# A change to a kernel

A Trainium2 kernel in raw Bass. Each change is traced through the code before it is run; then its result is given, and at the end why.

## The inputs

From the reference program:

~~~python
kernel_name = 'mk_perceiver_d2_seqx_r4_c3dc92'
~~~

The reference program's inputs, by name, type and shape:

~~~text
x: float32 [1, 128, 512]
ctx_2048: float32 [1, 12544, 512]
itok_BxS_0_1023: int32 [1, 128]
L0_xattn_W_kvc: float32 [512, 128]
L0_xattn_W_dq: float32 [512, 192]
L0_xattn_W_uq: float32 [192, 2048]
L0_xattn_W_qr: float32 [192, 1024]
L0_xattn_W_uk: float32 [128, 2048]
L0_xattn_W_kr: float32 [128, 64]
L0_xattn_W_uv: float32 [128, 2048]
L0_xattn_W_o: float32 [2048, 512]
L0_attn_proj_w: float32 [512, 512]
L0_attn_proj_b: float32 [512]
L0_attn_qkv_w: float32 [1536, 512]
L0_attn_qkv_b: float32 [1536]
L0_attn_attn_out_w: float32 [512, 512]
L0_attn_attn_out_b: float32 [512]
L0_attn_ln_g: float32 [512]
L0_attn_ln_b: float32 [512]
L0_attn_in_proj_w: float32 [2048, 512]
L0_attn_conv_w: float32 [1024, 4]
L0_attn_conv_b: float32 [1024]
L0_attn_x_proj_w: float32 [160, 1024]
L0_attn_dt_proj_w: float32 [1024, 128]
L0_attn_dt_proj_b: float32 [1024]
L0_attn_A_log: float32 [1024, 16]
L0_attn_D: float32 [1024]
L0_attn_out_proj_w: float32 [512, 1024]
L0_ffn_w1: float32 [1408, 512]
L0_ffn_w2: float32 [1408, 512]
L0_ffn_w3: float32 [512, 1408]
L1_xattn_wq: float32 [512, 512]
L1_xattn_bq: float32 [512]
L1_xattn_wkv: float32 [1024, 512]
L1_xattn_bkv: float32 [1024]
L1_xattn_wp: float32 [512, 512]
L1_xattn_bp: float32 [512]
L1_attn_wq_a: float32 [512, 384]
L1_attn_q_a_ln_w: float32 [384]
L1_attn_wq_b: float32 [384, 3072]
L1_attn_wkv_a: float32 [512, 192]
L1_attn_kv_a_ln_w: float32 [128]
L1_attn_wkv_b: float32 [128, 4096]
L1_attn_wo: float32 [2048, 512]
L1_ffn_router_w: float32 [32, 512]
L1_ffn_e_bias: float32 [32]
L1_ffn_W_gate: float32 [32, 512, 256]
L1_ffn_W_up: float32 [32, 512, 256]
L1_ffn_W_down: float32 [32, 256, 512]
L1_ffn_shared_gate: float32 [512, 512]
L1_ffn_shared_up: float32 [512, 512]
L1_ffn_shared_down: float32 [512, 512]
~~~

## The kernel

This version passes the check below. Parts that the changes do not touch are left out, as marked.

~~~python
from contextlib import ExitStack
import numpy as np
import concourse.bass as bass
from concourse import mybir
ALU = mybir.AluOpType
ACT = mybir.ActivationFunctionType
F32 = mybir.dt.float32
I32 = mybir.dt.int32
U32 = mybir.dt.uint32
F32R = mybir.dt.float32r
BF16 = mybir.dt.bfloat16
F16 = mybir.dt.float16
AX = mybir.AxisListType.X
P = 128
D = 512
KC = D // P
H = 16
LK = 12544
WIN = 9
TB = 8
NB = P // TB
WK = WIN * TB
# ... lines 23 to 26 left out
NS = 16
NE = 32
CAP = 5
# ... lines 30 to 51 left out
L1X_K = dict(h=(14336, 16384), l=(18432, 20480), qh=8192, ql=8704)
L1X_R = dict(kh=25344, kl=27392, vh=38528, vl=40576, ch=(29440, 31488), cl=(33536, 35584), mrow=24320, ones=24832,
# ... lines 54 to 66 stand in the diff
SLOTS = len(MOE_W["ring"])
GROUPS = 8
PER = 4
# ... lines 70 to 72 left out
        self.sem, self.names, self.n = sem, names, 0
        self.at = {name: i + 1 for i, name in enumerate(names)}
        assert len(self.at) == len(names)
    def done(self, name):
        assert self.names[self.n] == name, (self.names[self.n], name)
        self.n += 1
        return self.sem, 1
    def __getitem__(self, name):
        return self.sem, self.at[name]
PE_STEPS = [
    "xT0 q_latent0 q_nope0 q_rope0 q_abs0 g0 g1 g2 g3 g4 g5 g6 g7 g8 kc kr krT kb S0 PT0 oc oh0 y0",
# ... lines 84 to 106 stand in the diff
            return st.enter_context(nc.sbuf_tensor(name, shape, dt))
        def sem(name):
            return st.enter_context(nc.semaphore(name))
        big = sb("big", [P, BIG])
        base = nc.sbuf_base - 4 * BIG
        def half_tensor(name, off, *shape):
            return nc.alloc_sbuf_tensor_at(name, [P, *shape], F32R, offset=base + 4 * off)
# ... lines 114 to 123 left out
        key_l = [half_tensor(f"key_l_{k}", o, 4, KB) for k, o in enumerate(L1X_K["l"])]
        q_h = half_tensor("q_h", L1X_K["qh"], 4, P)
        q_l = half_tensor("q_l", L1X_K["ql"], 4, P)
# ... lines 127 to 132 stand in the diff
        cst = sb("cst", [P, 721])
        ones = sb("ones", [P, P])
        cols = sb("cols", [P, 204])
        sc = sb("sc", [P, 128])
        bn = sb("bn", [P, 6])
        var = sb("var", [P, 16])
        rstd = sb("rstd", [P, 16])
        mhalf = sb("mhalf", [P, 2])
        seg_i = sb("seg_i", [P, 1 + P], I32)
        idx = sb("idx", [P, WIN], U32)
        pk = st.enter_context(nc.psum_tensor("pk", [P, 8, 512], F32))
        ident = cst[:, 0:128]
        ropeT = cst[:, 128:256]
        before = cst[:, 256:384]
        causal = cst[:, 384:512]
        ropet = cst[:, 512:640]
        same = cst[:, 640:712]
        jrow = cst[:, 712:721]
        def R(off, *shape, rows=P):
            n = 1
            for s in shape:
                n *= s
            v = big[0:rows, off:off + n]
            if len(shape) == 1:
                return v
            names = "abcd"[:len(shape)]
            return v.rearrange(f"p ({' '.join(names)}) -> p {' '.join(names)}",
                               **dict(zip(names, shape)))
# ... lines 161 to 174 left out
        pe_s = Steps(sem("pe_steps"), PE_STEPS)
        act_s = Steps(sem("act_steps"), ACT_STEPS)
        dve_s = Steps(sem("dve_steps"), DVE_STEPS)
        dve_chain = sem("dve_chain")
        act_chain = sem("act_chain")
        var_ready = sem("var_ready")
        rstd_ready = sem("rstd_ready")
        consts_set = sem("consts_set")
        gathered = sem("gathered")
        gathered2 = sem("gathered2")
# ... lines 185 to 191 stand in the diff
        wv_split = sem("wv_split")
        wk_upper = sem("wk_upper_written")
# ... lines 194 to 249 left out
        def slot_gate_up(e):
            return R(MOE_W["ring"][e % SLOTS], KC, 512)
        def slot_down(e):
            return R(MOE_W["ring"][e % SLOTS] + GU, 2, 512)
        L = loads
        block = st.enter_context(nc.Block())
        @block.sync
        def _(sp):
            def load(dst, name, group):
                sp.dma_start(dst, A[name]).then_inc(L[group], 16)
# ... lines 260 to 320 left out
            sp.dma_start(R(w["rows"], 1024), A["rows4"].broadcast_to([P, 1024])).then_inc(L["l1x_wp"], 16)
# ... lines 322 to 355 left out
            sp.wait_ge(proj_done, PROJECTED)
            w = L1A_W
# ... lines 358 to 369 stand in the diff
                if b in (7, 9, 11, 13):
                    if b == 7:
                        sp.wait_ge(s_done, 4 * BLOCKS)
                        for odd in range(2):
                            sp.wait_ge(k_spilled[odd], 16 * ((BLOCKS + 1 - odd) // 2))
                            sp.wait_ge(v_spilled[odd], 16 * values_spilled_by(BLOCKS - 1 - (BLOCKS - 1 - odd) % 2))
# ... lines 376 to 416 stand in the diff
                    load_down(e)
            sp.wait_ge(*dve_s["x6"])
            sp.dma_start(out, xres[:, :]).then_inc(stored, 16)
            sp.wait_ge(stored, 16)
        @block.gpsimd
# ... lines 422 to 430 stand in the diff
            g2 = R(L0X_T["g2"], WIN, P)
# ... lines 432 to 469 left out
            for b in range(BLOCKS):
# ... lines 471 to 478 left out
                if b >= 1:
# ... lines 480 to 487 stand in the diff
            def turn(dst, src, n=P):
                return nc.tensor.transpose(dst, src, ident[0:n, 0:n])
            def turn_x(k, bank, src=xn, name=None):
                pe.wait_ge(*dve_s[f"xn{k}"])
                for c in range(KC):
                    m = turn(pk[:, bank, c * P:(c + 1) * P], src[:, c * P:(c + 1) * P])
                m.then_inc(*pe_s.done(f"xT{k}"))
            def project_T(bank, w, x, cols_, kcs, m0=0):
                for m_ in range(cols_):
                    for c in range(kcs):
                        m = mm(pk[:, bank + m_ // 4, (m_ % 4) * P:(m_ % 4 + 1) * P],
                               w[:, c, (m0 + m_) * P:(m0 + m_ + 1) * P], x[:, c, :],
                               start=(c == 0), stop=(c == kcs - 1))
                return m
            def project(bank, w, x, n, kcs, n0=0, start=True, stop=True):
                for c in range(kcs):
                    m = mm(pk[:, bank, 0:n], x[:, c, :], w[:, c, n0:n0 + n],
                           start=(start and c == 0), stop=(stop and c == kcs - 1),
                           skip_group_check=not (start and stop))
                return m
            def bank4(b, h, rows=P, n=P):
                return pk[0:rows, b + h // 4, (h % 4) * n:(h % 4 + 1) * n]
# ... lines 510 to 539 left out
            qc = R(w["dq"], 2, P, rows=96)
# ... lines 541 to 556 left out
            qn = R(t["qn"], H, P)
# ... lines 558 to 603 left out
            qa, qr, krT = R(t["qa"], NB, P), R(t["qr"], NB, P), R(t["krT"], WIN, P)
# ... lines 605 to 773 left out
            def scores(b, g):
# ... lines 775 to 780 left out
                for k, (q, x) in enumerate(((q_h, key_h), (q_l, key_h), (q_h, key_l))):
                    for j in range(4):
                        r = slice(32 * j, 32 * j + 32)
                        m = mm(pk[:, j, 0:n], q[r, g, :], x[b % 2][r, g, 0:n], start=(k == 0), stop=(k == 2),
                               skip_group_check=True)
                m.then_inc(s_done, 1)
            def turned_scores(T):
# ... lines 788 to 792 left out
                for j in range(4):
                    r = slice(32 * j, 32 * j + 32)
                    mm(pk[:, (4 * T + j) % 7, :], ones_r[r, :], neg_max_rows[r, :], start=True, stop=False,
                       skip_group_check=True)
# ... lines 797 to 802 left out
            def weigh(T):
# ... lines 804 to 807 left out
                for g in range(4):
                    for j in range(4):
                        h = 4 * g + j
                        m = mm(pk[32 * j:32 * j + 32, 7, g * P:(g + 1) * P], v_old[b % 2][:, kt, 32 * h:32 * h + 32],
                           p_T[T % 2][:, j, g * P:(g + 1) * P], start=(T == 0 and g == 0), stop=(T == NT - 1),
                           skip_group_check=True)
# ... lines 814 to 825 left out
            pe.wait_ge(*dve_s["xT4"])
            project_T(1, R(t["wqT"], KC, D), xT, 4, KC).then_inc(*pe_s.done("q4"))
            pe.wait_ge(*dve_s["q4"])
# ... lines 829 to 845 left out
            pe.wait_ge(*dve_s["xm4"])
# ... lines 847 to 849 left out
            m.then_inc(*pe_s.done("m4"))
            pe.wait_ge(*act_s["wpT4"])
            pe.wait_ge(*dve_s["m4"])
# ... lines 853 to 865 left out
            pe.wait_ge(*dve_s["o4"])
            for c in range(KC):
                m = turn(pk[:, 1, c * P:(c + 1) * P], xn[:, c * P:(c + 1) * P])
            m.then_inc(*pe_s.done("oT4"))
            pe.wait_ge(*dve_s["oT4"])
            project(2, R(w["wpT"], KC, D), xT, D, KC).then_inc(*pe_s.done("y4"))
            w, t = L1A_W, L1A_T
# ... lines 873 to 935 stand in the diff
                       R(t["g"], NE * CAP), start=True, stop=True)
            m.then_inc(*pe_s.done("xg6"))
            pe.wait_ge(*dve_s["gw6"])
# ... lines 939 to 960 stand in the diff
                pe.wait_ge(h_done, q + 1)
                for c in range(2):
                    m = turn(pk[:, 5, c * P:(c + 1) * P], hh[:, c, :])
                m.then_inc(hT_done, 1)
            def down(q):
                for j in range(PER):
                    e = PER * q + j
                    pe.wait_ge(down_in[e % SLOTS], 16 * (e // SLOTS + 1))
# ... lines 969 to 976 left out
            def combine(q):
                pe.wait_ge(y_copied, q + 1)
                mm(pk[:, 7, :], gwT[:, q, :], Y, start=False, stop=(q == GROUPS - 1),
# ... lines 980 to 991 stand in the diff
            def copy(dst, src):
                return nc.scalar.activation(dst, src, ACT.Copy)
            def two(name, off, bank, n=512, rows=P):
                act.wait_ge(*pe_s[name])
                return copy(R(off + 2 * n, 2, n, rows=rows), pk[0:rows, bank + 2:bank + 4, 0:n])
            t = L0X_T
            two("q_nope0", t["qn"], 2).then_inc(*act_s.done("qn0"))
            act.wait_ge(L["wv"], 16)
            copy(wv_h[:, :, :], R(FILL["raw_v"], KC, D)).then_inc(wv_upper, 1)
# ... lines 1001 to 1006 left out
            for j in (1, 3, 5, 7):
                act.wait_ge(*pe_s[f"g{j}"])
                copy(gT[:, j, :], pk[:, (6 + j) % 8, :]).then_inc(*act_s.done(f"g{j}"))
# ... lines 1010 to 1012 left out
            def fill_high(i):
                act.wait_ge(fill_loaded[i % 3], 16 * (i // 3 + 1))
                copy(fill_h[i % 3][:, :, :], fill_raw[i % 3]).then_inc(fill_upper, 1)
            def fill_take(i):
# ... lines 1017 to 1019 left out
                copy(fill_out[i % 3], pk[:, fill_bank(i), :]).then_inc(fill_copied, 1)
# ... lines 1021 to 1093 left out
            def decay(c, half):
                dA = R(t["dA"] + (c % 2) * 2048, NS, P)
                for s in range(8 * half, 8 * half + 8):
                    m = nc.scalar.activation(dA[:, s, :], dl[:, c, :], ACT.Exp,
                                             scale=cols[:, 76 + c * NS + s:77 + c * NS + s])
# ... lines 1099 to 1119 left out
            scale = float(32.0 ** -0.5)
            def ctx_high(b):
# ... lines 1122 to 1125 left out
                nc.scalar.activation(ctx_h[b % 2][:, 0:nt], ctx_raw[b % 2][:, 0:nt], ACT.Copy).then_inc(ctx_upper, 1)
            def take(b, what, g):
# ... lines 1128 to 1141 left out
                if what == "k":
                    act.wait_ge(proj_copied, i + 1)
                    copy(key_h[b % 2][:, g, 0:n], k_new[b % 2][:, g, 0:n]).then_inc(key_upper, 1)
            def weights(T):
# ... lines 1146 to 1150 left out
                nc.scalar.activation(p_T[T % 2][:, 0, :], pk[:, b0, :], ACT.Exp, scale=scale).then_inc(exp_done, 1)
# ... lines 1152 to 1160 left out
            act.wait_ge(*pe_s["wqT4"])
            copy(R(t["wqT"], 4, 512)[:, 2:4], pk[:, 2:4, :]).then_inc(*act_s.done("wqT4"))
# ... lines 1163 to 1169 left out
            copy(R(L1X_W["wpT"] + 1024, 2, 512), pk[:, 2:4, :]).then_inc(*act_s.done("wpT4"))
            for T in range(NT):
                weights(T)
# ... lines 1173 to 1202 stand in the diff
            for q in range(GROUPS):
                act.wait_ge(gu_done, q + 1)
                if q >= 1:
                    act.wait_ge(h_done, q)
                nc.scalar.activation(eg, pk[:, 3 + q % 2, 0:256], ACT.Silu).then_inc(eg_done, 1)
# ... lines 1208 to 1210 left out
                copy(hT, pk[:, 5, 0:256]).then_inc(hTc_done, 1)
        @block.vector
        def _(dve):
            V = nc.vector
            n_chain = [0]
            def link(ins):
                n_chain[0] += 1
                ins.then_inc(dve_chain, 1)
                dve.wait_ge(dve_chain, n_chain[0])
            def step(ins, name):
                ins.then_inc(*dve_s.done(name))
                dve.wait_ge(*dve_s[name])
            def two(name, off, bank, n=512, rows=P, key=None):
                dve.wait_ge(*pe_s[name])
                step(V.tensor_copy(R(off, 2, n, rows=rows), pk[0:rows, bank:bank + 2, 0:n]), key)
            def layernorm(n, src, dst, key):
# ... lines 1227 to 1229 left out
                V.tensor_scalar(var[:, n:n + 1], sc[:, k + 1:k + 2], 1e-5, None, ALU.add).then_inc(var_ready, 1)
                dve.wait_ge(rstd_ready, n + 1)
                ins = V.tensor_scalar(dst, src, sc[:, k:k + 1], rstd[:, n:n + 1], ALU.subtract, ALU.mult)
                step(ins, key) if key else link(ins)
            def copy_xT(k, bank):
                dve.wait_ge(*pe_s[f"xT{k}"])
                step(V.tensor_copy(xT[:, :, :].rearrange("p a b -> p (a b)"), pk[:, bank, :]), f"xT{k}")
            def bc(ap, *shape):
                return ap.broadcast_to(list(shape))
            w, t = L0X_W, L0X_T
            V.memset(ones[:, :], 1.0).then_inc(consts_set, 1)
# ... lines 1241 to 1261 left out
                m = V.tensor_copy(R(t["qa"], NB, H, TB)[:, :, 4 * b:4 * b + 4, :].rearrange("p b h t -> p h b t"),
                                  pk[:, 2 + b, :].rearrange("p (h b t) -> p h b t", h=4, b=NB))
# ... lines 1264 to 1323 left out
            def banks(b, n):
                return pk[:, b:b + n // 4, :].rearrange("p b (h t) -> p (b h) t", h=4)
# ... lines 1326 to 1352 left out
            step(V.tensor_copy(R(t["pT"], 2, 512), pk[:, 0:2, :]), "PT1")
# ... lines 1354 to 1412 left out
            for c in range(DC):
                dA, hs = R(t["dA"] + (c % 2) * 2048, NS, P), R(t["dB"][c % 3], NS, P)
# ... lines 1415 to 1465 left out
            dve.wait_ge(*pe_s["wqT4"])
# ... lines 1467 to 1470 left out
            dve.wait_ge(*pe_s["q4"])
# ... lines 1472 to 1476 left out
            step(V.tensor_tensor(q_l[:, :, :], qT, q_h[:, :, :].bitcast(F32), ALU.subtract), "q4s")
            for b in range(BLOCKS):
                for g in range(4):
                    dve.wait_ge(s_done, 4 * b + g + 1)
                    V.tensor_reduce(peak[:, b, 4 * g:4 * g + 4], pk[:, 0:4, 0:KEYS[b]], AX, ALU.max).then_inc(max_done, 1)
# ... lines 1482 to 1487 stand in the diff
            link(V.tensor_copy(neg_max_h[:, :], sc[:, 32:48]))
            link(V.tensor_tensor(sc[:, 48:64], sc[:, 32:48], neg_max_h[:, :].bitcast(F32), ALU.subtract))
            parts = xn[:, :].rearrange("p (g j r) -> p g j r", g=4, j=4)
            link(V.tensor_copy(parts[:, :, :, 0], sc[:, 32:48].rearrange("p (g j) -> p g j", g=4)))
            link(V.tensor_tensor(parts[:, :, :, 0], parts[:, :, :, 0], sc[:, 48:64].rearrange("p (g j) -> p g j", g=4), ALU.subtract))
            step(V.tensor_copy(parts[:, :, :, 1], sc[:, 48:64].rearrange("p (g j) -> p g j", g=4)), "xm4")
            dve.wait_ge(*pe_s["m4"])
            step(V.tensor_copy(neg_max_rows[:, :], pk[:, 4, :]), "m4")
# ... lines 1496 to 1506 left out
            heads = xn[:, :].rearrange("p (h d) -> p h d", h=H)
            link(V.tensor_tensor(heads, pk[:, 0, :].rearrange("p (h d) -> p h d", h=H), bc(sc[:, 16:32].unsqueeze(2), P, H, 32), ALU.mult))
            link(V.tensor_tensor(xn[:, :], xn[:, :], R(w["rows"], D), ALU.add))
            fake_quant([xn[:, :]], 32, "o4")
# ... lines 1511 to 1518 stand in the diff
            V.tensor_scalar(var[:, 5:6], sc[:, 9:10], 1e-5, None, ALU.add).then_inc(var_ready, 1)
# ... lines 1520 to 1564 stand in the diff
                link(V.tensor_reduce(sc[:, 32 + 8 * k:40 + 8 * k], p3[:, hs, :], AX, ALU.add))
# ... lines 1566 to 1580 stand in the diff
            score, selm, biased = R(sm, NE), R(sm + 64, NE), R(sm + 32, NE)
            msk8 = R(t["msk"], 8, 8)
            dve.wait_ge(*act_s["rt6"])
            dve.wait_ge(L["router"], 48)
            link(V.tensor_tensor(biased, score, R(w["eb"], NE), ALU.add))
# ... lines 1586 to 1615 left out
            step(V.tensor_tensor(selm, above, level, ALU.add), "sel6")
            wsel = R(sm + 256, NE)
            link(V.tensor_tensor(wsel, score, selm, ALU.mult))
            link(V.tensor_reduce(sc[:, 16:17], wsel, AX, ALU.add))
# ... lines 1620 to 1641 stand in the diff
            for q in range(GROUPS):
                dve.wait_ge(eg_done, q + 1)
# ... lines 1644 to 1649 stand in the diff
                V.tensor_copy(Y, pk[:, 6, :]).then_inc(y_copied, 1)
            dve.wait_ge(cb_done, GROUPS)
            step(V.tensor_tensor(xres[:, :], pk[:, 7, :], xres[:, :], ALU.add), "x6")
def _chunks(a, p=P):
    k, n = a.shape
    return np.ascontiguousarray(a.reshape(k // p, p, n).transpose(1, 0, 2)).reshape(p, -1)
def _swapped(a):
    return np.concatenate([a, a[..., 32:], a[..., :32]], axis=-1)
# ... lines 1658 to 1662 left out
def kernel(**inputs):
# ... lines 1664 to 1666 left out
    cc = np.concatenate
# ... lines 1668 to 1674 left out
    ropet = rope[:P]
# ... lines 1676 to 1681 stand in the diff
    a["qr"] = _chunks(_swapped(I[p + "qr"].reshape(192, H, 64)).reshape(192, -1), 96)
    a["uk"] = np.ascontiguousarray(I[p + "uk"].reshape(P, H, P).transpose(2, 1, 0)).reshape(P, -1)
# ... lines 1684 to 1709 left out
    a["rows4"] = cc([I[p + "bkv"][D:], I[p + "bp"]])[None]
    p = "L1_attn_"
# ... lines 1712 to 1718 stand in the diff
    a["kbv"] = np.ascontiguousarray(kb[:, :, P:]).reshape(P, -1)
    a["wo5"] = _chunks(I[p + "wo"])
# ... lines 1721 to 1739 left out
~~~

## The check

Each version is built for the chip and then run in the instruction-level simulator with its race detector on. The run must end, and the outputs must be finite and agree with the reference within bounds. A version can fail by a data race, a semaphore race, a deadlock, NaN or inf, wrong values, a read of memory that it has not written, or a refusal by the build. The simulator fills memory that was never written with NaN and refuses most reads of bytes that still belong to an earlier tile.

## Change 1, to the kernel above

~~~diff
--- before.py
+++ after.py
@@ -54,13 +54,13 @@
              mh=24960)
 FILL = dict(raw_v=40576, raw=(42624, 43136, 43648), h=(44160, 44672, 45184), l=(45696, 46208, 46720),
             out=(47232, 47744, 48256))
-L1A_W = dict(qbn=25344, qbp=31488, qa=37632, kva=39168, kbk=40192, kbv=44800, wo=0)
-L1A_T = dict(ql=23552, qlT=23936, ckv=24320, kT=24576, kpe=24832, sq=24960, qn=25344, kn=27392, p=29440,
-             qp=31488, v=33536, rows=47872)
-MOE_W = dict(su=31488, sg=44800, router=46848, eb=46976, sd=29440,
-             ring=(8192, 11264, 14336, 17408, 20480, 35584, 38656, 41728, 0, 3072))
-MOE_T = dict(xg=25344, big=33536, gw=33536, gwT=34560, sm=23552, g=23872, sgt=24032, eg=24544, hh=24800, hT=25056,
-             msk=47008, y=48096)
+L1A_W = dict(qbn=25344, qbp=31488, qa=34560, kva=36096, kbk=37120, kbv=39168, wo=0)
+L1A_T = dict(ql=23552, qlT=23936, ckv=24320, kT=24576, kpe=24960, kn=34560, mask=36608, qc=37120, qs=38144, qn=25344,
+             p=29440, v=27392, pT=25344, o=29440, rows=47872, ropes=48384, ident=48640)
+MOE_W = dict(su=39680, sg=37632, router=48384, eb=48512, sd=25344,
+             ring=(8192, 11264, 14336, 17408, 20480, 41728, 44800, 31488, 34560, 0, 3072, 28416, 38656))
+MOE_T = dict(xg=27392, big=48608, gw=6144, gwT=7168, sm=23552, g=23872, sgt=24032, eg=24544, hh=24800, hT=25056,
+             msk=48544, y=47872)
 BIG = 48768
 SLOT = 3072
 GU = 2048
@@ -84,23 +84,23 @@
     "xT1 h1 qk1 v1 gam0 S1 PT1 c1 ao1 gam1 xT2 u2 gam2 z2 dt2 bc2 dl2 B2 C2 ys0 ys1 ys2 ys3 ys4 ys5 ys6 ys7 y2",
     "xT3 x13 x23 y3",
     "wqT4 xT4 q4 wpT4 m4 oq4 den4 oT4 y4",
-    "xT5 ql5 ckv5 qlT5 kT5 qn5 qp5 kn5 S5 v5 PT5 o5 y5",
-    "xT6 rt6 sg6 su6 pos6 xg6 gt6 sd6"]
+    "xT5 ckv5 ql5 kT5 qlT5 kn5 qn5 qp5a qp5b S5a S5b v5 PT5a PT5b o5a o5b y5",
+    "xT6 rt6 sg6 pos6 xg6 gt6 su6 sd6"]
 ACT_STEPS = [
     "qn0 qa0 g1 g3 g5 g7 kb P0 PT0 oc oh0",
     "P1 wr0 wr1 z2 cs2 wt0 Bb2 y_exp2 eA2 wr2 dA0 dA1 dA2 dA3 dA4 dA5 dA6 dA7 wt1 wt2",
     "e3",
     "wqT4 wpT4 on4",
-    "qn5 kn5 v5 P5a P5b PT5 o5",
-    "xz6 rt6 sg6 gz6 xg6 gt6"]
+    "kn5 qn5 P5a P5b v5 PT5a o5a",
+    "z6 gz6 rt6 sg6 xg6 gt6"]
 DVE_STEPS = [
     "xn0 xT0 idx qc0 qn0 qr0 qa0 g0 g2 g4 g6 g8 kc kr krT kb sub0 P0 PT0 oc oh0 x1",
     "xn1 xT1 h1 wsum0 qk1 v1 gam0 sub1 P1 PT1 c1 wsum1 ao1 xn2 xT2 gam1 wsum2 wc0 gam2 u2 conv2 wc1 dtbc2 "
     "dlin2 sp2 Bb2 delta2 ud2 sc0 hc0 sc1 hc1 sc2 hc2 sc3 hc3 sc4 hc4 sc5 hc5 sc6 hc6 sc7 hc7 y2s y2 wc2 x2",
     "xn3 xT3 wq4 h3 x3",
-    "wqT4 xn4 xT4 q4 q4s wp4_0 wp4_1 wp4_2 wp4_3 xm4 m4 o4 oT4 x4",
-    "xn5 xT5 ql5 kpe5 kT5 qn5 qp5 kn5 sub5a sub5b v5 P5a P5b PT5 o5 x5",
-    "xn6 xT6 sel6 sg6 pick6 gw6 xg6 gt6 x6"]
+    "wqT4 xn4 xT4 q4 q4s wp4_0 wp4_1 wp4_2 wp4_3 xb4 xm4 m4 o4 oT4 x4",
+    "xn5 xT5 kpe5 kT5 ql5 qlT5 kn5 mask5 qn5 qp5a qp5b sub5a sub5b P5a P5b PT5b o5b x5",
+    "xn6 xT6 sel6 pick6 gw6 xg6 gt6 sg6 x6"]
 def build(nc, A, out):
     with ExitStack() as st:
         def sb(name, shape, dt=F32):
@@ -127,6 +127,8 @@
         neg_max_rows = half_tensor("neg_max_rows", r["mrow"], 512)
         ones_r = half_tensor("ones_r", r["ones"], P)
         neg_max_h = half_tensor("neg_max_h", r["mh"], H)
+        ident_r = half_tensor("ident_r", L1A_T["ident"], P)
+        mask_r = half_tensor("mask_r", L1A_T["mask"], 4, P)
         xres = sb("xres", [P, D])
         xn = sb("xn", [P, D])
         xT = sb("xT", [P, KC, P])
@@ -185,7 +187,7 @@
         loads = {n: sem("ld_" + n) for n in (
             "x cst seg l0x_a l0x_b l0x_c l0x_d l0x_o cols rows0 wv l0a_a l0a_b l0a_c l0a_d l0a_o w1 w2 w3 l1x_wq l1x_wp l1x_k "
             "ctx0 ctx1 l1a_q l1a_k l1a_o router shared shared_d").split()}
-        gate_up_in = [sem(f"ld_gate_up{s}") for s in range(SLOTS)]
+        gate_up_in = [[sem(f"ld_gate_up_{part}{s}") for s in range(SLOTS)] for part in "ab"]
         down_in = [sem(f"ld_down{s}") for s in range(SLOTS)]
         stored = sem("stored")
         wv_upper = sem("wv_upper_written")
@@ -358,12 +360,13 @@
             load(R(w["qa"], 1536), "qa5", "l1a_q")
             load(R(w["kva"], 1024), "kva", "l1a_q")
             load(R(w["qbn"], 6144), "qbn", "l1a_q")
-            load(R(w["qbp"], 6144), "qbp", "l1a_q")
+            load(R(w["qbp"], 3072), "qbp", "l1a_q")
             for b in range(2, BLOCKS):
                 fetch(b)
                 if b == 3:
                     sp.wait_ge(*dve_s["xm4"])
                     sp.dma_start(R(L1A_T["rows"], D), A["rows5"].broadcast_to([P, D])).then_inc(L["l1a_k"], 16)
+                    load(R(L1A_T["ropes"], 256), "ropes", "l1a_k")
                     load(R(w["kbk"], 2048), "kbk", "l1a_k")
                 if b == 5:
                     load(R(w["kbv"], 2048), "kbv", "l1a_k")
@@ -376,41 +379,45 @@
                     o = 2048 * ((b - 7) // 2)
                     sp.dma_start(R(w["wo"] + o, 2048), A["wo5"][:, o:o + 2048]).then_inc(L["l1a_o"], 16)
             moe = A["moe"]
-            def load_gate_up(e):
-                sp.dma_start(slot_gate_up(e), moe[e, :, 0:GU]).then_inc(gate_up_in[e % SLOTS], 16)
+            def load_gate_up(e, part):
+                cs = slice(2 * part, 2 * part + 2)
+                sp.dma_start(slot_gate_up(e)[:, cs, :], moe[e, :, 1024 * part:1024 * part + 1024].rearrange(
+                    "p (c n) -> p c n", c=2)).then_inc(gate_up_in[part][e % SLOTS], 16)
             def load_down(e):
                 sp.dma_start(slot_down(e), moe[e, :, GU:SLOT]).then_inc(down_in[e % SLOTS], 16)
+            def load_expert(e):
+                load_gate_up(e, 0)
+                load_gate_up(e, 1)
+                load_down(e)
             sp.wait_ge(*dve_s["x4"])
-            for e in range(5):
-                load_gate_up(e)
-                load_down(e)
-            sp.wait_ge(*pe_s["qp5"])
-            load_gate_up(5)
-            load_down(5)
+            for e in range(7):
+                load_expert(e)
+            sp.wait_ge(*pe_s["qp5b"])
+            load_expert(7)
             w = MOE_W
-            sp.wait_ge(*pe_s["kn5"])
-            for e in (6, 7):
-                load_gate_up(e)
-                load_down(e)
-            sp.wait_ge(*pe_s["S5"])
-            load(R(w["su"], 2048), "suw", "shared")
+            sp.wait_ge(*pe_s["S5b"])
+            load_expert(8)
             sp.wait_ge(*pe_s["v5"])
             load(R(w["router"], 128), "router", "router")
             sp.dma_start(R(w["eb"], NE), A["ebias"].broadcast_to([P, NE])).then_inc(L["router"], 16)
             sp.dma_start(R(MOE_T["msk"], 64), A["moec"].broadcast_to([P, 64])).then_inc(L["router"], 16)
             load(R(w["sg"], 2048), "sgw", "shared")
-            sp.wait_ge(*pe_s["PT5"])
+            load(R(w["su"], 2048), "suw", "shared")
+            sp.wait_ge(*pe_s["o5b"])
             load(R(w["sd"], 2048), "sdw", "shared_d")
             sp.wait_ge(*pe_s["y5"])
-            for e in (8, 9):
-                load_gate_up(e)
-                load_down(e)
+            for e in (9, 10, 11):
+                load_expert(e)
             for q in range(GROUPS):
                 freed = [e for e in range(PER * q + SLOTS, PER * q + SLOTS + PER) if e < NE]
                 if freed:
                     sp.wait_ge(gu_done, q + 1)
-                for e in freed:
-                    load_gate_up(e)
+                for part in range(2):
+                    for e in freed:
+                        load_gate_up(e, part)
+                if q == 0:
+                    sp.wait_ge(*pe_s["su6"])
+                    load_expert(12)
                 if freed:
                     sp.wait_ge(dn_done, q + 1)
                 for e in freed:
@@ -422,9 +429,9 @@
         def _(pool):
             nc.gpsimd.memset(mhalf[:, :], -0.5).then_inc(consts_set, 1)
             pool.wait_ge(consts_set, 2)
-            def inverse_root(n, c, k=1):
+            def inverse_root(n, c):
                 pool.wait_ge(var_ready, n + 1)
-                nc.gpsimd.tensor_tensor(rstd[:, c:c + k], var[:, c:c + k], mhalf[:, 0:k], ALU.pow).then_inc(rstd_ready, 1)
+                nc.gpsimd.tensor_tensor(rstd[:, c:c + 1], var[:, c:c + 1], mhalf[:, 0:1], ALU.pow).then_inc(rstd_ready, 1)
             inverse_root(0, 0)
             pool.wait_ge(*dve_s["idx"])
             g = R(L0X_T["g"], WIN, D)
@@ -480,8 +487,9 @@
                     key_low_parts(b - 1)
             key_low_parts(BLOCKS - 1)
             inverse_root(5, 5)
-            inverse_root(6, 6, 2)
-            inverse_root(7, 8)
+            inverse_root(6, 6)
+            inverse_root(7, 7)
+            inverse_root(8, 8)
         @block.tensor
         def _(pe):
             mm = nc.tensor.matmul
@@ -873,63 +881,88 @@
             turn_x(5, 0)
             pe.wait_ge(*dve_s["xT5"])
             pe.wait_ge(L["l1a_q"], 64)
+            project(2, R(w["kva"], KC, 256), xT, 256, KC).then_inc(*pe_s.done("ckv5"))
             project(1, R(w["qa"], KC, 384), xT, 384, KC).then_inc(*pe_s.done("ql5"))
-            project(2, R(w["kva"], KC, 256), xT, 256, KC).then_inc(*pe_s.done("ckv5"))
+            pe.wait_ge(*dve_s["kpe5"])
+            turn(pk[:, 3, 0:P], R(t["ckv"], P))
+            for c in range(2):
+                m = turn(pk[:, 3, (1 + c) * P:(2 + c) * P], R(t["kpe"], 2, P)[:, c, :])
+            m.then_inc(*pe_s.done("kT5"))
+            pe.wait_ge(L["l1a_k"], 64)
+            pe.wait_ge(*dve_s["kT5"])
+            ckT, qlT = R(t["kT"], 3, P), R(t["qlT"], 3, P)
+            kbk = R(w["kbk"], 1, 2048)
+            project_T(4, kbk, ckT, 8, 1)
             pe.wait_ge(*dve_s["ql5"])
-            ql = R(t["ql"], 3, P)
             for c in range(3):
-                m = turn(pk[:, 3, c * P:(c + 1) * P], ql[:, c, :])
+                m = turn(pk[:, 2, c * P:(c + 1) * P], R(t["ql"], 3, P)[:, c, :])
             m.then_inc(*pe_s.done("qlT5"))
-            pe.wait_ge(*dve_s["kpe5"])
-            turn(pk[:, 4, 0:P], R(t["ckv"], P))
-            turn(pk[:, 4, P:2 * P], R(t["kpe"], P)).then_inc(*pe_s.done("kT5"))
-            pe.wait_ge(*dve_s["kT5"])
-            qlT = R(t["qlT"], 3, P)
+            project_T(6, kbk, ckT, 8, 1, m0=8).then_inc(*pe_s.done("kn5"))
+            pe.wait_ge(*dve_s["qlT5"])
             project_T(0, R(w["qbn"], 3, 2048), qlT, H, 3).then_inc(*pe_s.done("qn5"))
-            project_T(4, R(w["qbp"], 3, 2048), qlT, H, 3).then_inc(*pe_s.done("qp5"))
+            pe.wait_ge(*dve_s["kn5"])
+            wqp = R(w["qbp"], 3, 1024)
+            project_T(4, wqp, qlT, 4, 3).then_inc(*pe_s.done("qp5a"))
+            project_T(5, wqp, qlT, 4, 3, m0=4).then_inc(*pe_s.done("qp5b"))
+            def place(h):
+                return 8 * (h // 8) + 4 * (h % 2) + (h % 8) // 2
+            qn, kn, qc5, qs5 = R(t["qn"], H, P), R(t["kn"], H, P), R(t["qc"], 8, P), R(t["qs"], 8, P)
             pe.wait_ge(*dve_s["qn5"])
             pe.wait_ge(*act_s["qn5"])
-            ckT = R(t["kT"], 2, P)
-            pe.wait_ge(L["l1a_k"], 48)
-            project_T(0, R(w["kbk"], 1, 2048), ckT, H, 1).then_inc(*pe_s.done("kn5"))
-            pe.wait_ge(*dve_s["kn5"])
             pe.wait_ge(*act_s["kn5"])
-            qn, qp, kn = R(t["qn"], H, P), R(t["qp"], H, P), R(t["kn"], H, P)
-            for h in range(H):
-                mm(bank4(0, h), qn[:, h, :], kn[:, h, :], start=True, stop=False)
-                m = mm(bank4(0, h), qp[:, h, :], ckT[:, 1, :], start=False, stop=True)
-            m.then_inc(*pe_s.done("S5"))
+            pe.wait_ge(*dve_s["mask5"])
+            for k, half in enumerate("ab"):
+                heads = range(8 * k, 8 * k + 8)
+                for b in range(2):
+                    if k:
+                        pe.wait_ge(*dve_s["qp5b"])
+                    mm(pk[:, 2 + 2 * k + b, :], ident_r[:, :], mask_r[:, :, :], start=True, stop=False, skip_group_check=True)
+                for h in heads:
+                    mm(bank4(2, place(h)), qn[:, h, :], kn[:, h, :], start=False, stop=False, skip_group_check=True)
+                pe.wait_ge(*dve_s["qp5" + half])
+                for q_part, c in ((qc5, 1), (qs5, 2)):
+                    for h in heads:
+                        r = slice(64 * (h % 2), 64 * (h % 2) + 64)
+                        m = mm(bank4(2, place(h)), q_part[r, h // 2, :], ckT[r, c, :], start=False, stop=(c == 2),
+                               skip_group_check=True)
+                m.then_inc(*pe_s.done("S5" + half))
             for b in range(4):
-                m = mm(pk[:, 4 + b, :], ckT[:, 0, :], R(w["kbv"], 2048)[:, b * 512:(b + 1) * 512], start=True, stop=True)
+                m = mm(pk[:, (6 + b) % 8, :], ckT[:, 0, :], R(w["kbv"], 2048)[:, b * 512:(b + 1) * 512], start=True, stop=True)
             m.then_inc(*pe_s.done("v5"))
-            pe.wait_ge(*dve_s["v5"])
+            pr = R(t["p"], H, P)
+            for k, half in enumerate("ab"):
+                pe.wait_ge(*dve_s["P5" + half])
+                for i in range(8 * k, 8 * k + 8):
+                    m = turn(bank4(2, i), pr[:, i, :])
+                m.then_inc(*pe_s.done("PT5" + half))
+            v, pT = R(t["v"], H, P), R(t["pT"], H, P)
             pe.wait_ge(*act_s["v5"])
-            pr = R(t["p"], H, P)
-            for h in range(H):
-                if h % 8 == 0:
-                    pe.wait_ge(*dve_s["P5a" if h == 0 else "P5b"])
-                m = turn(bank4(4, h), pr[:, h, :])
-            m.then_inc(*pe_s.done("PT5"))
-            pe.wait_ge(*dve_s["PT5"])
-            pe.wait_ge(*act_s["PT5"])
-            v, pT = R(t["v"], H, P), R(t["kn"], H, P)
-            for h in range(H):
-                m = mm(bank4(0, h), v[:, h, :], pT[:, h, :], start=True, stop=True)
-            m.then_inc(*pe_s.done("o5"))
-            pe.wait_ge(*dve_s["o5"])
-            pe.wait_ge(*act_s["o5"])
+            pe.wait_ge(*act_s["PT5a"])
+            by_place = sorted(range(H), key=place)
+            for i, h in enumerate(by_place):
+                if i == 8:
+                    pe.wait_ge(*dve_s["PT5b"])
+                m = mm(pk[:, (6 + i // 4) % 8, (i % 4) * P:(i % 4 + 1) * P], v[:, h, :], pT[:, i, :], start=True, stop=True)
+                if i % 8 == 7:
+                    m.then_inc(*pe_s.done("o5" + "ab"[i // 8]))
+            wo, o5 = R(w["wo"], H, D), R(t["o"], H, P)
+            pe.wait_ge(*act_s["o5a"])
             pe.wait_ge(L["l1a_o"], 64)
-            project(4, R(w["wo"], H, D), R(t["qn"], H, P), D, H).then_inc(*pe_s.done("y5"))
+            for i, h in enumerate(by_place):
+                if i == 8:
+                    pe.wait_ge(*dve_s["o5b"])
+                m = mm(pk[:, 2, :], o5[:, i, :], wo[:, h, :], start=(i == 0), stop=(i == H - 1))
+            m.then_inc(*pe_s.done("y5"))
             w, t = MOE_W, MOE_T
             turn_x(6, 0)
             pe.wait_ge(*dve_s["xT6"])
             pe.wait_ge(L["router"], 48)
             project(1, R(w["router"], KC, NE), xT, NE, KC).then_inc(*pe_s.done("rt6"))
             pe.wait_ge(L["shared"], 32)
-            project_T(3, R(w["sg"], KC, D), xT, 4, KC).then_inc(*pe_s.done("sg6"))
-            project_T(4, R(w["su"], KC, D), xT, 4, KC).then_inc(*pe_s.done("su6"))
+            project_T(2, R(w["sg"], KC, D), xT, 4, KC).then_inc(*pe_s.done("sg6"))
+            pe.wait_ge(*act_s["rt6"])
             pe.wait_ge(*dve_s["sel6"])
-            mm(pk[:, 2, 0:NE], before, R(t["sm"] + 64, NE), start=True, stop=True).then_inc(*pe_s.done("pos6"))
+            mm(pk[:, 1, NE:2 * NE], before, R(t["sm"] + 64, NE), start=True, stop=True).then_inc(*pe_s.done("pos6"))
             pe.wait_ge(*dve_s["pick6"])
             for c in range(KC):
                 m = mm(pk[:, 5 + c // 2, (c % 2) * NE * CAP:(c % 2 + 1) * NE * CAP], xn[:, c * P:(c + 1) * P],
@@ -939,22 +972,20 @@
             for q in range(GROUPS):
                 m = turn(pk[:, q // 4, (q % 4) * P:(q % 4 + 1) * P], R(t["gw"], GROUPS, P)[:, q, :])
             m.then_inc(*pe_s.done("gt6"))
-            pe.wait_ge(*dve_s["sg6"])
-            pe.wait_ge(L["shared_d"], 16)
-            project(7, R(w["sd"], KC, D), R(t["sgt"], KC, P), D, KC, stop=False).then_inc(*pe_s.done("sd6"))
-            xg = R(t["xg"], KC, NE, 32)
+            xg = R(t["xg"], KC, NE, CAP)
             gwT = R(t["gwT"], GROUPS, P)
             hh, hT, Y = R(t["hh"], 2, P), R(t["hT"], 2, P), R(t["y"], D)
             def gate_up(q):
-                for j in range(PER):
-                    e = PER * q + j
-                    pe.wait_ge(gate_up_in[e % SLOTS], 16 * (e // SLOTS + 1))
                 if q >= 2:
                     pe.wait_ge(h_done, q - 1)
                 for c in range(KC):
+                    if c % 2 == 0:
+                        for j in range(PER):
+                            e = PER * q + j
+                            pe.wait_ge(gate_up_in[c // 2][e % SLOTS], 16 * (e // SLOTS + 1))
                     for j in range(PER):
                         e = PER * q + j
-                        m = mm(pk[32 * j:32 * j + 32, 3 + q % 2, :], xg[:, c, e, :], slot_gate_up(e)[:, c, :],
+                        m = mm(pk[32 * j:32 * j + CAP, 3 + q % 2, :], xg[:, c, e, :], slot_gate_up(e)[:, c, :],
                                start=(c == 0), stop=(c == KC - 1), skip_group_check=True)
                 m.then_inc(gu_done, 1)
             def turn_h(q):
@@ -980,12 +1011,19 @@
                    skip_group_check=True).then_inc(cb_done, 1)
             pe.wait_ge(*dve_s["xg6"])
             pe.wait_ge(*act_s["xg6"])
-            pe.wait_ge(*dve_s["gt6"])
-            pe.wait_ge(*act_s["gt6"])
+            pe.wait_ge(*act_s["z6"])
             for q in range(GROUPS):
                 gate_up(q)
+                if q == 0:
+                    project_T(7, R(w["su"], KC, D), xT, 4, KC).then_inc(*pe_s.done("su6"))
                 turn_h(q)
                 down(q)
+                if q == 0:
+                    pe.wait_ge(*dve_s["sg6"])
+                    pe.wait_ge(L["shared_d"], 16)
+                    project(7, R(w["sd"], KC, D), R(t["sgt"], KC, P), D, KC, stop=False).then_inc(*pe_s.done("sd6"))
+                    pe.wait_ge(*dve_s["gt6"])
+                    pe.wait_ge(*act_s["gt6"])
                 combine(q)
         @block.scalar
         def _(act):
@@ -1173,30 +1211,32 @@
             act.wait_ge(pv_done, NT)
             copy(R(L1X_T["oT"], 512), pk[:, 7, :]).then_inc(*act_s.done("on4"))
             t = L1A_T
+            two("kn5", t["kn"], 4).then_inc(*act_s.done("kn5"))
             two("qn5", t["qn"], 0).then_inc(*act_s.done("qn5"))
-            two("kn5", t["kn"], 0).then_inc(*act_s.done("kn5"))
-            two("v5", t["v"], 4).then_inc(*act_s.done("v5"))
             for k, half in enumerate("ab"):
                 act.wait_ge(*dve_s["sub5" + half])
                 p5 = R(t["p"] + 1024 * k, 1024)
                 nc.scalar.activation(p5, p5, ACT.Exp, scale=float(192.0 ** -0.5)).then_inc(*act_s.done("P5" + half))
-            two("PT5", t["kn"], 4).then_inc(*act_s.done("PT5"))
-            two("o5", t["qn"], 0).then_inc(*act_s.done("o5"))
+            act.wait_ge(*pe_s["v5"])
+            copy(R(t["v"], 2, 512), pk[:, 6:8, :])
+            copy(R(t["v"] + 1024, 2, 512), pk[:, 0:2, :]).then_inc(*act_s.done("v5"))
+            act.wait_ge(*pe_s["PT5a"])
+            copy(R(t["pT"], 2, 512), pk[:, 2:4, :]).then_inc(*act_s.done("PT5a"))
+            act.wait_ge(*pe_s["o5a"])
+            copy(R(t["o"], 2, 512), pk[:, 6:8, :]).then_inc(*act_s.done("o5a"))
             t = MOE_T
+            act.wait_ge(*dve_s["PT5b"])
+            nc.scalar.activation(pk[:, 3:5, :], ones[:, 0:1].unsqueeze(2).broadcast_to([P, 2, 512]), ACT.Copy,
+                                 scale=0.0).then_inc(*act_s.done("z6"))
             act.wait_ge(*dve_s["x5"])
-            nc.scalar.activation(R(t["xg"], 4096), ones[:, 0:1].broadcast_to([P, 4096]), ACT.Copy,
-                                 scale=0.0).then_inc(*act_s.done("xz6"))
+            nc.scalar.activation(R(t["gw"], 1024), ones[:, 0:1].broadcast_to([P, 1024]), ACT.Copy,
+                                 scale=0.0).then_inc(*act_s.done("gz6"))
             act.wait_ge(*pe_s["rt6"])
             nc.scalar.activation(R(t["sm"], NE), pk[:, 1, 0:NE], ACT.Sigmoid).then_inc(*act_s.done("rt6"))
             act.wait_ge(*pe_s["sg6"])
-            nc.scalar.activation(R(t["sgt"], 512), pk[:, 3, :], ACT.Silu).then_inc(*act_s.done("sg6"))
-            act.wait_ge(*dve_s["sel6"])
-            nc.scalar.activation(R(t["gw"], 1024), ones[:, 0:1].broadcast_to([P, 1024]), ACT.Copy,
-                                 scale=0.0).then_inc(*act_s.done("gz6"))
+            nc.scalar.activation(R(t["sgt"], 512), pk[:, 2, :], ACT.Silu).then_inc(*act_s.done("sg6"))
             act.wait_ge(*pe_s["xg6"])
-            act.wait_ge(*act_s["xz6"])
-            copy(R(t["xg"], KC, NE, 32)[:, 2:4, :, 0:CAP],
-                 pk[:, 6, 0:2 * NE * CAP].rearrange("p (c e s) -> p c e s", c=2, e=NE)).then_inc(*act_s.done("xg6"))
+            copy(R(t["xg"] + 320, 320), pk[:, 6, 0:320]).then_inc(*act_s.done("xg6"))
             act.wait_ge(*pe_s["gt6"])
             copy(R(t["gwT"] + 512, 512), pk[:, 1, :]).then_inc(*act_s.done("gt6"))
             eg, hT = R(t["eg"], 256), R(t["hT"], 256)
@@ -1482,6 +1522,8 @@
                 if 2 <= b < 2 + KC:
                     dve.wait_ge(L["l1x_wp"], 32)
                     fake_quant([wp[:, b - 2, :]], 64, f"wp4_{b - 2}")
+                if b == 2 + KC:
+                    step(V.tensor_tensor(xres[:, :], xres[:, :], R(w["rows"] + D, D), ALU.add), "xb4")
             dve.wait_ge(max_done, 4 * BLOCKS)
             link(V.tensor_reduce(sc[:, 16:32], peak.rearrange("p b h -> p h b"), AX, ALU.max))
             link(V.tensor_scalar(sc[:, 32:48], sc[:, 16:32], -1.0, None, ALU.mult))
@@ -1511,8 +1553,7 @@
             dve.wait_ge(*pe_s["oT4"])
             step(V.tensor_copy(xT[:, :, :].rearrange("p a b -> p (a b)"), pk[:, 1, :]), "oT4")
             dve.wait_ge(*pe_s["y4"])
-            link(V.tensor_tensor(xres[:, :], pk[:, 2, :], xres[:, :], ALU.add))
-            step(V.tensor_tensor(xres[:, :], xres[:, :], R(w["rows"] + D, D), ALU.add), "x4")
+            step(V.tensor_tensor(xres[:, :], pk[:, 2, :], xres[:, :], ALU.add), "x4")
             w, t = L1A_W, L1A_T
             link(V.bn_stats(bn[:, :], xres[:, :]))
             link(V.bn_aggr(sc[:, 8:10], bn[:, :]))
@@ -1520,45 +1561,53 @@
             dve.wait_ge(rstd_ready, 6)
             step(V.tensor_scalar(xn[:, :], xres[:, :], sc[:, 8:9], rstd[:, 5:6], ALU.subtract, ALU.mult), "xn5")
             copy_xT(5, 0)
-            dve.wait_ge(L["l1a_k"], 48)
-            ql, ckv = R(t["ql"], 384), R(t["ckv"], 256)
+            dve.wait_ge(L["l1a_k"], 64)
+            ql, ckv = R(t["ql"], 384), R(t["ckv"], P)
+            k4 = R(t["kpe"], 2, 2, 64)
+            turned = xn[:, 0:P]
+            def mean_square(n, src, c, key=None):
+                link(V.bn_stats(bn[:, :], src))
+                link(V.bn_aggr(sc[:, c:c + 2], bn[:, :]))
+                link(V.scalar_tensor_tensor(out=sc[:, c + 2:c + 3], in0=sc[:, c:c + 1], scalar=sc[:, c:c + 1],
+                                            in1=sc[:, c + 1:c + 2], op0=ALU.mult, op1=ALU.add))
+                V.tensor_scalar(var[:, n:n + 1], sc[:, c + 2:c + 3], 1e-6, None, ALU.add).then_inc(var_ready, 1)
+            dve.wait_ge(*pe_s["ckv5"])
+            mean_square(6, pk[:, 2, 0:P], 8)
+            link(V.tensor_tensor(turned, pk[:, 2, P:2 * P], ropet, ALU.mult))
+            for i in range(2):
+                V.tensor_tensor(k4[:, 0, i, :], turned[:, 0:64], turned[:, 64:128], ALU.add)
+                V.tensor_tensor(k4[:, 1, i, 0:32], turned[:, 32:64], turned[:, 96:128], ALU.add)
+                m = V.tensor_tensor(k4[:, 1, i, 32:64], turned[:, 0:32], turned[:, 64:96], ALU.add)
+            link(m)
+            dve.wait_ge(rstd_ready, 7)
+            step(V.scalar_tensor_tensor(out=ckv, in0=pk[:, 2, 0:P], scalar=rstd[:, 6:7], in1=R(t["rows"] + 384, P),
+                                        op0=ALU.mult, op1=ALU.mult), "kpe5")
             dve.wait_ge(*pe_s["ql5"])
-            link(V.tensor_copy(ql, pk[:, 1, 0:384]))
-            dve.wait_ge(*pe_s["ckv5"])
-            link(V.tensor_copy(ckv, pk[:, 2, 0:256]))
-            scr = R(t["sq"], 384)
-            link(V.tensor_tensor(scr, ql, ql, ALU.mult))
-            link(V.tensor_reduce(sc[:, 12:13], scr, AX, ALU.add))
-            link(V.tensor_scalar(var[:, 6:7], sc[:, 12:13], 1.0 / 384, 1e-6, ALU.mult, ALU.add))
-            link(V.tensor_tensor(scr[:, 0:P], ckv[:, 0:P], ckv[:, 0:P], ALU.mult))
-            link(V.tensor_reduce(sc[:, 13:14], scr[:, 0:P], AX, ALU.add))
-            V.tensor_scalar(var[:, 7:8], sc[:, 13:14], 1.0 / 128, 1e-6, ALU.mult, ALU.add).then_inc(var_ready, 1)
-            dve.wait_ge(rstd_ready, 7)
-            step(V.scalar_tensor_tensor(out=ql, in0=ql, scalar=rstd[:, 6:7], in1=R(t["rows"], 384), op0=ALU.mult, op1=ALU.mult), "ql5")
-            link(V.scalar_tensor_tensor(out=ckv[:, 0:P], in0=ckv[:, 0:P], scalar=rstd[:, 7:8], in1=R(t["rows"] + 384, P), op0=ALU.mult, op1=ALU.mult))
-            link(V.tensor_tensor(ckv[:, P:2 * P], ckv[:, P:2 * P], ropet, ALU.mult))
-            c2 = R(t["ckv"] + P, 2, 64)
-            step(V.tensor_tensor(R(t["kpe"], 2, 64), bc(c2[:, 0:1, :], P, 2, 64), bc(c2[:, 1:2, :], P, 2, 64), ALU.add), "kpe5")
+            mean_square(7, pk[:, 1, 0:384], 11)
+            dve.wait_ge(*pe_s["kT5"])
+            step(V.tensor_copy(R(t["kT"], 384), pk[:, 3, 0:384]), "kT5")
+            dve.wait_ge(rstd_ready, 8)
+            step(V.scalar_tensor_tensor(out=ql, in0=pk[:, 1, 0:384], scalar=rstd[:, 7:8], in1=R(t["rows"], 384),
+                                        op0=ALU.mult, op1=ALU.mult), "ql5")
             dve.wait_ge(*pe_s["qlT5"])
-            link(V.tensor_copy(R(t["qlT"], 384), pk[:, 3, 0:384]))
-            dve.wait_ge(*pe_s["kT5"])
-            step(V.tensor_copy(R(t["kT"], 256), pk[:, 4, 0:256]), "kT5")
+            step(V.tensor_copy(R(t["qlT"], 384), pk[:, 2, 0:384]), "qlT5")
+            two("kn5", t["kn"], 4, key="kn5")
+            link(V.tensor_copy(ident_r[:, :], ident))
+            step(V.tensor_scalar(mask_r[:, :, :], bc(causal.unsqueeze(1), P, 4, P), -1.0, 1.0e30, ALU.add, ALU.mult), "mask5")
             two("qn5", t["qn"], 0, key="qn5")
-            dve.wait_ge(*pe_s["qp5"])
-            step(V.tensor_tensor(R(t["qp"], H, P), pk[:, 4:8, :].rearrange("p b (h t) -> p (b h) t", h=4),
-                                 bc(ropeT.unsqueeze(1), P, H, P), ALU.mult), "qp5")
-            two("kn5", t["kn"], 0, key="kn5")
-            link(V.tensor_scalar(xn[:, 0:P], causal, -1.0, 3.0e38, ALU.add, ALU.mult))
+            for k, half in enumerate("ab"):
+                dve.wait_ge(*pe_s["qp5" + half])
+                src = pk[:, 4 + k, :].rearrange("p (m t) -> p m t", m=4)
+                for part, c in (("qc", 0), ("qs", 1)):
+                    m = V.tensor_tensor(R(t[part] + 512 * k, 4, P), src, bc(R(t["ropes"] + P * c, P).unsqueeze(1), P, 4, P), ALU.mult)
+                step(m, "qp5" + half)
             p3 = R(t["p"], H, P)
-            dve.wait_ge(*pe_s["S5"])
-            sps = pk[:, 0:4, :].rearrange("p b (h t) -> p (b h) t", h=4)
-            link(V.tensor_tensor(p3, sps, bc(xn[:, 0:P].unsqueeze(1), P, H, P), ALU.add))
-            link(V.tensor_reduce(sc[:, 16:32], p3, AX, ALU.max))
             for k, half in enumerate("ab"):
                 hs = slice(8 * k, 8 * k + 8)
-                step(V.tensor_tensor(p3[:, hs, :], p3[:, hs, :], bc(sc[:, 16 + 8 * k:24 + 8 * k].unsqueeze(2), P, 8, P),
+                dve.wait_ge(*pe_s["S5" + half])
+                link(V.tensor_reduce(sc[:, 16 + 8 * k:24 + 8 * k], banks(2 + 2 * k, 8), AX, ALU.max))
+                step(V.tensor_tensor(p3[:, hs, :], banks(2 + 2 * k, 8), bc(sc[:, 16 + 8 * k:24 + 8 * k].unsqueeze(2), P, 8, P),
                                      ALU.subtract), "sub5" + half)
-            two("v5", t["v"], 4, key="v5")
             for k, half in enumerate("ab"):
                 hs = slice(8 * k, 8 * k + 8)
                 dve.wait_ge(*act_s["P5" + half])
@@ -1566,15 +1615,17 @@
                 link(V.reciprocal(sc[:, 48 + 8 * k:56 + 8 * k], sc[:, 32 + 8 * k:40 + 8 * k]))
                 step(V.tensor_tensor(p3[:, hs, :], p3[:, hs, :], bc(sc[:, 48 + 8 * k:56 + 8 * k].unsqueeze(2), P, 8, P),
                                      ALU.mult), "P5" + half)
-            two("PT5", t["kn"], 4, key="PT5")
-            two("o5", t["qn"], 0, key="o5")
+            dve.wait_ge(*pe_s["PT5b"])
+            step(V.tensor_copy(R(t["pT"] + 1024, 2, 512), pk[:, 4:6, :]), "PT5b")
+            dve.wait_ge(*pe_s["o5b"])
+            step(V.tensor_copy(R(t["o"] + 1024, 2, 512), pk[:, 0:2, :]), "o5b")
             dve.wait_ge(*pe_s["y5"])
-            step(V.tensor_tensor(xres[:, :], pk[:, 4, :], xres[:, :], ALU.add), "x5")
+            step(V.tensor_tensor(xres[:, :], pk[:, 2, :], xres[:, :], ALU.add), "x5")
             w, t = MOE_W, MOE_T
             link(V.bn_stats(bn[:, :], xres[:, :]))
             link(V.bn_aggr(sc[:, 8:10], bn[:, :]))
             V.tensor_scalar(var[:, 8:9], sc[:, 9:10], 1e-5, None, ALU.add).then_inc(var_ready, 1)
-            dve.wait_ge(rstd_ready, 8)
+            dve.wait_ge(rstd_ready, 9)
             step(V.tensor_scalar(xn[:, :], xres[:, :], sc[:, 8:9], rstd[:, 8:9], ALU.subtract, ALU.mult), "xn6")
             copy_xT(6, 0)
             sm = t["sm"]
@@ -1620,22 +1671,16 @@
             link(V.tensor_scalar(sc[:, 16:17], sc[:, 16:17], 1e-20, None, ALU.add))
             link(V.reciprocal(sc[:, 17:18], sc[:, 16:17]))
             link(V.tensor_scalar(wsel, wsel, sc[:, 17:18], 2.5, ALU.mult, ALU.mult))
-            dve.wait_ge(*pe_s["su6"])
-            dve.wait_ge(*act_s["sg6"])
-            sgt = R(t["sgt"], 512)
-            step(V.tensor_tensor(sgt, pk[:, 4, :], sgt, ALU.mult), "sg6")
             dve.wait_ge(*pe_s["pos6"])
             G = R(t["g"], NE, CAP)
             for k in range(CAP):
-                m = V.scalar_tensor_tensor(out=G[:, :, k], in0=pk[:, 2, 0:NE], scalar=float(k), in1=selm,
+                m = V.scalar_tensor_tensor(out=G[:, :, k], in0=pk[:, 1, NE:2 * NE], scalar=float(k), in1=selm,
                                            op0=ALU.is_equal, op1=ALU.mult)
             step(m, "pick6")
             dve.wait_ge(*act_s["gz6"])
             step(V.tensor_tensor(R(t["gw"], NE, 32)[:, :, 0:CAP], G, bc(wsel.unsqueeze(2), P, NE, CAP), ALU.mult), "gw6")
             dve.wait_ge(*pe_s["xg6"])
-            dve.wait_ge(*act_s["xz6"])
-            step(V.tensor_copy(R(t["xg"], KC, NE, 32)[:, 0:2, :, 0:CAP],
-                               pk[:, 5, 0:2 * NE * CAP].rearrange("p (c e s) -> p c e s", c=2, e=NE)), "xg6")
+            step(V.tensor_copy(R(t["xg"], 320), pk[:, 5, 0:320]), "xg6")
             dve.wait_ge(*pe_s["gt6"])
             step(V.tensor_copy(R(t["gwT"], 512), pk[:, 0, :]), "gt6")
             eg, hh, Y = R(t["eg"], 256), R(t["hh"], 256), R(t["y"], D)
@@ -1644,6 +1689,11 @@
                 if q >= 1:
                     dve.wait_ge(hT_done, q)
                 V.tensor_tensor(hh, pk[:, 3 + q % 2, 256:512], eg, ALU.mult).then_inc(h_done, 1)
+                if q == 0:
+                    dve.wait_ge(*pe_s["su6"])
+                    dve.wait_ge(*act_s["sg6"])
+                    sgt = R(t["sgt"], 512)
+                    step(V.tensor_tensor(sgt, pk[:, 7, :], sgt, ALU.mult), "sg6")
                 dve.wait_ge(dn_done, q + 1)
                 if q >= 1:
                     dve.wait_ge(cb_done, q)
@@ -1676,6 +1726,8 @@
     same = (np.arange(P)[:, None] % TB == np.arange(WK)[None, :] % TB)
     a["cst"] = cc([np.eye(P), ropet.T, i < j, j <= i, ropet, same, np.tile(np.arange(WIN), (P, 1))], axis=1).astype(np.float32)
     a["ropek"] = rope
+    co, si = ropet[:, 0:32].T, ropet[:, 96:128].T
+    a["ropes"] = cc([np.tile(co, (4, 1)), np.tile(cc([si, -si]), (2, 1))], axis=1).astype(np.float32)
     p = "L0_xattn_W_"
     a["dq"] = _chunks(I[p + "dq"])
     a["uq"] = _chunks(I[p + "uq"], 96)
@@ -1712,7 +1764,7 @@
     a["qa5"] = _chunks(I[p + "wq_a"])
     qb = I[p + "wq_b"].reshape(384, H, 192)
     a["qbn"] = _chunks(np.ascontiguousarray(qb[:, :, :P]).reshape(384, -1))
-    a["qbp"] = _chunks(_swapped(qb[:, :, P:]).reshape(384, -1))
+    a["qbp"] = _chunks(np.ascontiguousarray(qb[:, :, P:]).reshape(384, -1))
     a["kva"] = _chunks(cc([I[p + "wkv_a"][:, :P], _swapped(I[p + "wkv_a"][:, P:])], axis=1))
     kb = I[p + "wkv_b"].reshape(P, H, 2 * P)
     a["kbk"] = np.ascontiguousarray(kb[:, :, :P]).reshape(P, -1)
~~~

### Trace

1. The diff, hunk by hunk.
- L1A_W, L1A_T, MOE_W, MOE_T: new offsets in `big` (48768 words); the ring grows from 10 to 13 slots.
- Step lists: reordered and renamed for L1A and MOE; `xb4`, `z6` added.
- `ident_r`, `mask_r`: new F32R aliases at 48640 (128) and 36608 (512).
- `gate_up_in`: now two lists, parts a and b.
- SP: `qbp` is 3072 wide, `ropes` is new, expert loads re-gated.
- Pool: `inverse_root` without `k`; calls 5..8.
- PE: L1A rewritten (banks 0..7); MOE: `su6`, `sd6` moved into q = 0, M = CAP.
- ACT and DVE: matching reads; `z6` zeroes banks 3 and 4; rms by `bn_stats`.
- Host: `ropes`, unswapped `qbp`.

2. Offsets during L1A. qbn is 25344–31488, qbp ends at 34560, qa at 36096, kva at 37120, kbk at 39168, kbv at 41216. After `proj_done` the old loads already covered 25344–40192, and at b == 3 old kbk reached 42240, so the new loads lie inside freed ranges. `ropes` takes 48384–48640 at b == 3. Could rows4 lie there, still needed for `o4`? It is 1024 words and 48768 − 48384 is only 384; the L1A rows at 47872–48384 were already loaded at that point, so rows4 cannot sit above them. fill_out[2] (48256–48768) was already overlapped by those rows. Other L1X offsets are left out.

3. Reuse inside L1A. kn (34560–36608) and mask (36608–37120) lie over qa and kva; DVE and ACT write them after pe `kn5`, which follows `ckv5` and `ql5`. qc and qs (37120–39168) lie over kbk, written after `qp5a`, later than `kn5`. qn, v and p lie over qbn, written after `qn5`, `v5` and `S5a`. pT lies over qn, after `PT5a`, which follows `S5b`. o lies over p, after `o5a`, which follows both transposes. The Trainium skill's TensorE page says matmuls complete in program order, so one later PE increment covers earlier reads.

4. Load counts. l1a_q: qa5, kva, qbn, qbp give 64. l1a_k: rows, ropes, kbk, kbv give 64, and both PE and DVE wait for 64. These close.

5. Step order. PE issues ckv5 ql5 kT5 qlT5 kn5 qn5 qp5a qp5b S5a S5b v5 PT5a PT5b o5a o5b y5, as listed. DVE: kpe5 kT5 ql5 qlT5 kn5 mask5 qn5 qp5a qp5b sub5a sub5b P5a P5b PT5b o5b x5, as listed. ACT: kn5 qn5 P5a P5b v5 PT5a o5a z6 gz6 rt6 sg6 xg6 gt6, as listed. MOE lists match, with PE su6, sd6 and DVE sg6 inside q == 0.

6. Rstd counters. var_ready reaches 6 at xn5, then 7, 8, 9; pool calls wait 6, 7, 8, 9; DVE waits rstd_ready 6, 7, 8, 9. `sc` gets mean, variance, then mean·mean + var, which is E[x²]. Columns 8–10 and 11–13 are separate.

7. PSUM in L1A. ckv is in bank 2, ql in 1, kT in 3. `qlT5` reuses bank 2 after `kpe5`, the last read of ckv there. kn uses 4–7; qn uses 0–3 after dve kT5, ql5 and qlT5. qp goes to 4 and 5 after dve `kn5`. The mask matmul takes 2 and 3 after both qn5 copies; half b takes 4 and 5 behind `pe.wait_ge(*dve_s["qp5b"])`. v takes 6, 7, 0, 1, whose readers (act kn5, dve qn5) were waited for. PT takes 2–3 and 4–5 after P5a and P5b. o takes 6, 7, 0, 1 after act v5. y takes 2 after act o5a, which follows the PT5a copy.

8. Do the 64-row score matmuls put two row tiles into one bank? The skill's PSUM page warns of that collision. `place` gives h = 0, 1, 2, 3, …, 7 → 0, 4, 1, 5, …, 7: even heads (rows 0–63) go to bank 2, odd heads (64–127) to bank 3. Half b is likewise split over 4 and 5. No row tiles share a bank.

9. Accumulation in that bank: the mask matmul has start=True over all 512 columns, everything later start=False, so one clear and then adds. ident.T @ mask gives (causal − 1)·1e30 at [query, key], finite. The moving operand is [P,4,P] against an output of [P,512]: both 512 elements per partition. The builder's shape check is not printed, so a small doubt stays.

10. Rope algebra. The old product implies rope = [cos, cos, −sin, sin]. qrot·krot = q1(cos k1 + sin k2) + q2(cos k2 − sin k1). qc is q·cos against krot; qs is q·[si, −si] against [k2, k1]. `k4[:, 1, i, 0:32]` adds turned[32:64] and turned[96:128], which is k2, and the other half is k1. Both are stored twice for the two partition halves. The host `ropes` is [128, 256]. Heads 2m and 2m+1 fill column tile m, matching `q_part[r, h // 2, :]`. Values agree.

11. Head permutation: `by_place[i]` is the head whose place is i; v and wo are taken at h, pT and o at i. The order is consistent.

12. Ring gates. Slot 7 (31488–34560, qbp) waits for qp5b. Slot 8 (34560–37632: kn, mask, part of qc) waits for S5b. sg and su (37632–41728: qc, qs, kbv) and router, eb, msk (over ropes) wait for v5. sd (over pT) waits for o5b. Slots 9–11 (wo, v tail, o) wait for y5. Slot 12 (38656–41728) lies over sg and su and waits for `su6`.

13. Expert loop. q = 0 frees 13–16 (slots 0–3), q = 1 17–20 (slots 4–7), q = 4 29–31, then none. gate_up(3) needs 12–15: 12 comes after su6, which follows gate_up(0); 13–15 after gu_done 1. Expert 26 waits for 48 on slot 0's three semaphores, each load issued only after the preceding use. No cycle appears.

14. MOE banks: router 1 [0:32], pos6 1 [32:64] after act `rt6`; sg 2; xg 5 and 6; gt 0 and 1 after gw6. su goes to 7, read by DVE `sg6`, waited for before sd overwrites 7. gt6 is waited for before combine(0). DVE issues h_done 1 before waiting for su6, which PE issues before turn_h. This closes without a deadlock.

15. Are the unused 27 partitions per quadrant defined now that gate_up writes only 5 rows? `z6` writes zeros to pk[:, 3:5] after dve PT5b and its own PT5a copy; PE waits for `z6`; nothing else writes banks 3 and 4 before gate_up. The skill's PSUM page says start clears bits, not data, and inactive partitions keep data. So later rounds reread zeros.

16. Small places. `xb4` runs at b == 6 after the l1x_wp wait of 32, and x4 adds only y. gw (6144) is zeroed after x5, when wo is read. `big` at 48608 has 160 words; its size is in lines left out. Nothing printed contradicts it.

17. No ordering, bank or value fault was found. The riskiest access is ACT and DVE reading, after gate_up, rows written only by `z6`, closed by `pe.wait_ge(*act_s["z6"])`. Remaining doubt lies with the builder's view of the 3-D mask operand and the unseen offsets. The forecast is a pass.

Verdict before the run: it passes the check (chance of passing: 80 in 100).

### Result

The version passed the check. It also gave the right result on a Trainium2 chip.

## Why change 1 passed

A near version read memory that it had not written, or went out of bounds:

~~~text
RuntimeError: Attempt to read data for sbuf tensor rstd (id: 41) accessed memory that's uninitialized
~~~

From that version to this one:

~~~diff
--- before.py
+++ after.py
@@ -1626,5 +1626,5 @@
             link(V.bn_aggr(sc[:, 8:10], bn[:, :]))
             V.tensor_scalar(var[:, 8:9], sc[:, 9:10], 1e-5, None, ALU.add).then_inc(var_ready, 1)
-            dve.wait_ge(rstd_ready, 8)
+            dve.wait_ge(rstd_ready, 9)
             step(V.tensor_scalar(xn[:, :], xres[:, :], sc[:, 8:9], rstd[:, 8:9], ALU.subtract, ALU.mult), "xn6")
             copy_xT(6, 0)
~~~

The easiest place to break is the `rstd_ready` count. The old `inverse_root(6, 6, 2)` made two columns of `rstd` with one increment. The new kernel issues one column per call, ending in `inverse_root(6, 6)`, `inverse_root(7, 7)` and `inverse_root(8, 8)`. By the code's rule, call n waits for `var_ready` n + 1 and adds 1 to `rstd_ready`, so column 8 is written by the ninth increment.

`dve.wait_ge(rstd_ready, 9)` keeps this right. The DVE waits before `xn5`, `kpe5`, `ql5` and `xn6` are 6, 7, 8 and 9, for columns 5, 6, 7 and 8.

The near version differs only in waiting for 8 before `xn6`. DVE had already waited for that value before `ql5`, so the wait held nothing back. `rstd[:, 8:9]` could then be read before Pool's power operation wrote it. The message names `rstd` as uninitialized, which fits; it does not print the column or instruction, so column 8 is likely, on the strength of the one changed line.

The rewritten banks and ring loads also hold: for example `z6` fills banks 3 and 4 before `gate_up` writes only `CAP` rows per quadrant.

The trace in hindsight. Step 6 decides the case: it counts pool waits of 6 to 9 and matching DVE waits of 6 to 9, which is what the near version breaks. Step 17 ranks the zeroed rows of `gate_up` as riskiest, and step 15 closes them soundly.

The pass settles the doubt in step 9 about the `[P, 4, P]` mask operand, which the build accepted, and the doubts in steps 2 and 16 about offsets, as far as the run shows. Step 2 rested on left-out offsets of the L1X buffers, and step 16 on the left-out size of `big`. The chip run gave the right result too.

To carry over. When one call that fills two columns under a single semaphore increment is split into two calls, recount every later wait on that semaphore, because a stale threshold may already be met before the new column is written.
